# Graph attention row-scale step and capacity FFN start-up: vector-engine order, weight-load semaphores and scalar-engine exp placement

A Trainium2 kernel in raw Bass, reviewed for correctness before it was run.

## The reference

~~~python
import numpy as np
import jax
import jax.numpy as jnp
def _softmax(x, axis=-1):
    return jax.nn.softmax(x, axis=axis)
def _gelu(x):
    return jax.nn.gelu(x, approximate=True)
def _silu(x):
    return jax.nn.silu(x)
def _sigmoid(x):
    return jax.nn.sigmoid(x)
def _layernorm(x, axis=-1, eps=1e-05):
    m = jnp.mean(x, axis=axis, keepdims=True)
    v = jnp.var(x, axis=axis, keepdims=True)
    return (x - m) / jnp.sqrt(v + eps)
def _scatter_add(tgt, idx, src, axis=0):
    return tgt.at[idx].add(src)
def _segment_sum(src, seg, n):
    return jax.ops.segment_sum(src, seg, n)
kernel_name = 'mk_adj_ffn_d2_adj_r2_a63536'
def setup_inputs(seed: int=0):
    np.random.seed(seed)
    _w = jnp.asarray
    def _rec_inputs():
        import jax
        import jax.numpy as jnp
        _gk = jax.random.key(seed)
        x = -0.0002928 + 1 * jax.random.normal(jax.random.fold_in(_gk, 1), (3327, 256), jnp.float32)
        _a = jax.random.bernoulli(jax.random.fold_in(_gk, 2), 0.00480914, (3327, 3327))
        _af = _a.astype(jnp.float32)
        adj = _af
        return (x, adj)
    x, adj = _rec_inputs()
    def _L0_gnn_setup():
        import jax, jax.numpy as jnp
        import numpy as np
        IN_C, HID_C = (256, 256)
        ALPHA = 0.2
        N = 4096
        NEG_BIG = -9000000000000000.0
        key = jax.random.key(seed)
        k1, k2, k3, k4, k5, k6, k7 = jax.random.split(key, 7)
        h = jax.random.normal(k1, (N, IN_C), dtype=jnp.float32)
        adj = jax.random.randint(k2, (N, N), 0, 2).astype(jnp.float32)
        gain = np.sqrt(2.0 / (1.0 + ALPHA ** 2))
        lim_W = gain * np.sqrt(6.0 / (2 * IN_C + HID_C))
        W = jax.random.uniform(k3, (2 * IN_C, HID_C), jnp.float32, -lim_W, lim_W)
        lim_a = np.sqrt(1.0 / HID_C)
        a_w = jax.random.uniform(k4, (HID_C,), jnp.float32, -lim_a, lim_a)
        a_b = jax.random.uniform(k5, (), jnp.float32, -lim_a, lim_a)
        lim_fc = np.sqrt(1.0 / IN_C)
        fc_w = jax.random.uniform(k6, (IN_C, HID_C), jnp.float32, -lim_fc, lim_fc)
        fc_b = jax.random.uniform(k7, (HID_C,), jnp.float32, -lim_fc, lim_fc)
        return {'h': h, 'adj': adj, 'W': W, 'a_w': a_w, 'a_b': a_b, 'fc_w': fc_w, 'fc_b': fc_b}
    _L0_gnn_all = _L0_gnn_setup()
    _L0_gnn_in = {k: v for k, v in _L0_gnn_all.items() if k in ('W', 'a_w', 'a_b', 'fc_w', 'fc_b')}
    del _L0_gnn_all
    def _L0_ffn_setup():
        import jax, jax.numpy as jnp
        import numpy as np
        E = 64
        K = 2
        CAP = 256
        H = 256
        FFN = 1024
        B, S = (8, 2048)
        key = jax.random.key(seed)
        ks = jax.random.split(key, 6)
        hidden_states = jax.random.normal(ks[0], (B, S, H), dtype=jnp.float32)
        router_w = jax.random.normal(ks[1], (E, H), dtype=jnp.float32) * (0.01 / np.sqrt(H))
        w1 = jax.random.normal(ks[2], (FFN, H), dtype=jnp.float32) * (1.0 / np.sqrt(H))
        b1 = jnp.zeros((FFN,), dtype=jnp.float32)
        w2 = jax.random.normal(ks[3], (H, FFN), dtype=jnp.float32) * (1.0 / np.sqrt(FFN))
        b2 = jnp.zeros((H,), dtype=jnp.float32)
        return {'hidden_states': hidden_states, 'router_w': router_w, 'w1': w1, 'b1': b1, 'w2': w2, 'b2': b2}
    _L0_ffn_all = _L0_ffn_setup()
    _L0_ffn_in = {k: v for k, v in _L0_ffn_all.items() if k in ('router_w', 'w1', 'b1', 'w2', 'b2')}
    del _L0_ffn_all
    def _L1_gnn_setup():
        import jax, jax.numpy as jnp
        import numpy as np
        N = 8192
        F_IN = 256
        F_OUT = 256
        key = jax.random.key(seed)
        k = jax.random.split(key, 6)
        h = jax.random.normal(k[0], (N, F_IN), dtype=jnp.float32)
        adj = jax.random.uniform(k[1], (N, N), dtype=jnp.float32)
        W_neigh = jax.random.normal(k[2], (F_OUT, F_IN), dtype=jnp.float32) * (1.0 / np.sqrt(F_IN))
        b_neigh = jax.random.normal(k[3], (F_OUT,), dtype=jnp.float32) * 0.01
        W_self = jax.random.normal(k[4], (F_OUT, F_IN), dtype=jnp.float32) * (1.0 / np.sqrt(F_IN))
        b_self = jax.random.normal(k[5], (F_OUT,), dtype=jnp.float32) * 0.01
        return {'h': h, 'adj': adj, 'W_neigh': W_neigh, 'b_neigh': b_neigh, 'W_self': W_self, 'b_self': b_self}
    _L1_gnn_all = _L1_gnn_setup()
    _L1_gnn_in = {k: v for k, v in _L1_gnn_all.items() if k in ('W_neigh', 'b_neigh', 'W_self', 'b_self')}
    del _L1_gnn_all
    def _L1_ffn_setup():
        import jax, jax.numpy as jnp
        import numpy as np
        B, S, D, DFF, E, K = (4, 1024, 256, 512, 8, 2)
        key = jax.random.key(seed)
        ks = jax.random.split(key, 5)
        x = jax.random.normal(ks[0], (B, S, D), dtype=jnp.float32)
        Wg = jax.random.normal(ks[1], (D, E), dtype=jnp.float32) * 0.02
        bg = jnp.zeros((E,), dtype=jnp.float32)
        W1 = jax.random.normal(ks[2], (E, D, 2 * DFF), dtype=jnp.float32) * 0.02
        b1 = jnp.zeros((E, 2 * DFF), dtype=jnp.float32)
        W2 = jax.random.normal(ks[3], (E, DFF, D), dtype=jnp.float32) * 0.02
        b2 = jnp.zeros((E, D), dtype=jnp.float32)
        return {'x': x, 'Wg': Wg, 'bg': bg, 'W1': W1, 'b1': b1, 'W2': W2, 'b2': b2}
    _L1_ffn_all = _L1_ffn_setup()
    _L1_ffn_in = {k: v for k, v in _L1_ffn_all.items() if k in ('Wg', 'bg', 'W1', 'b1', 'W2', 'b2')}
    del _L1_ffn_all
    return {'x': x, 'adj': adj, 'L0_gnn_W': _L0_gnn_in['W'], 'L0_gnn_a_w': _L0_gnn_in['a_w'], 'L0_gnn_a_b': _L0_gnn_in['a_b'], 'L0_gnn_fc_w': _L0_gnn_in['fc_w'], 'L0_gnn_fc_b': _L0_gnn_in['fc_b'], 'L0_ffn_router_w': _L0_ffn_in['router_w'], 'L0_ffn_w1': _L0_ffn_in['w1'], 'L0_ffn_b1': _L0_ffn_in['b1'], 'L0_ffn_w2': _L0_ffn_in['w2'], 'L0_ffn_b2': _L0_ffn_in['b2'], 'L1_gnn_W_neigh': _L1_gnn_in['W_neigh'], 'L1_gnn_b_neigh': _L1_gnn_in['b_neigh'], 'L1_gnn_W_self': _L1_gnn_in['W_self'], 'L1_gnn_b_self': _L1_gnn_in['b_self'], 'L1_ffn_Wg': _L1_ffn_in['Wg'], 'L1_ffn_bg': _L1_ffn_in['bg'], 'L1_ffn_W1': _L1_ffn_in['W1'], 'L1_ffn_b1': _L1_ffn_in['b1'], 'L1_ffn_W2': _L1_ffn_in['W2'], 'L1_ffn_b2': _L1_ffn_in['b2']}
def reference(x, adj, L0_gnn_W, L0_gnn_a_w, L0_gnn_a_b, L0_gnn_fc_w, L0_gnn_fc_b, L0_ffn_router_w, L0_ffn_w1, L0_ffn_b1, L0_ffn_w2, L0_ffn_b2, L1_gnn_W_neigh, L1_gnn_b_neigh, L1_gnn_W_self, L1_gnn_b_self, L1_ffn_Wg, L1_ffn_bg, L1_ffn_W1, L1_ffn_b1, L1_ffn_W2, L1_ffn_b2):
    import jax
    import jax.numpy as jnp
    def _L0_gnn_ref(h, adj, W, a_w, a_b, fc_w, fc_b):
        import jax, jax.numpy as jnp
        import numpy as np
        IN_C, HID_C = (256, 256)
        ALPHA = 0.2
        N = 4096
        NEG_BIG = -9000000000000000.0
        Wh1 = h @ W[:IN_C]
        Wh2 = h @ W[IN_C:]
        s1 = Wh1 @ a_w
        s2 = Wh2 @ a_w
        e = s1[:, None] + s2[None, :] + a_b
        e = jnp.where(e >= 0, e, ALPHA * e)
        e = jnp.where(adj > 0, e, NEG_BIG)
        att = jax.nn.softmax(e, axis=1)
        return att @ (h @ fc_w + fc_b)
    def _L0_ffn_ref(hidden_states, router_w, w1, b1, w2, b2):
        import jax, jax.numpy as jnp
        import numpy as np
        E = 64
        K = 2
        CAP = 256
        H = 256
        FFN = 1024
        B, S = (8, 2048)
        orig_shape = hidden_states.shape
        x = hidden_states.reshape(-1, orig_shape[-1])
        T = x.shape[0]
        N = T * K
        logits = jnp.einsum('th,eh->te', x, router_w)
        probs_full = jax.nn.softmax(logits, axis=-1)
        probs, idx = jax.lax.top_k(probs_full, K)
        flat_e = idx.reshape(-1)
        flat_p = probs.reshape(-1)
        order = jnp.argsort(flat_e, stable=True)
        sorted_e = flat_e[order]
        counts = jnp.zeros((E,), jnp.int32).at[flat_e].add(1)
        offsets = jnp.concatenate([jnp.zeros((1,), jnp.int32), jnp.cumsum(counts)[:-1]])
        pos = jnp.arange(N, dtype=jnp.int32) - offsets[sorted_e]
        keep = pos < CAP
        slot = sorted_e * CAP + jnp.minimum(pos, CAP - 1)
        dest = jnp.where(keep, slot, E * CAP)
        tok = order // K
        buf = jnp.zeros((E * CAP + 1, x.shape[-1]), x.dtype).at[dest].set(x[tok])
        buf = buf[:-1]
        h = jax.nn.gelu(jnp.einsum('nh,fh->nf', buf, w1) + b1, approximate=False)
        y = jnp.einsum('nf,hf->nh', h, w2) + b2
        gate = jnp.where(keep, flat_p[order], 0.0)
        contrib = y[jnp.minimum(slot, E * CAP - 1)] * gate[:, None]
        out = jnp.zeros_like(x).at[tok].add(contrib)
        return out.reshape(orig_shape)
    def _L1_gnn_ref(h, adj, W_neigh, b_neigh, W_self, b_self):
        import jax, jax.numpy as jnp
        import numpy as np
        N = 8192
        F_IN = 256
        F_OUT = 256
        deg = jnp.sum(adj, axis=1, keepdims=True) + 1e-05
        adj_norm = adj / deg
        h_neigh = adj_norm @ h
        out = h_neigh @ W_neigh.T + b_neigh + h @ W_self.T + b_self
        return jax.nn.relu(out)
    def _L1_ffn_ref(x, Wg, bg, W1, b1, W2, b2):
        import jax, jax.numpy as jnp
        import numpy as np
        B, S, D, DFF, E, K = (4, 1024, 256, 512, 8, 2)
        n_experts = W1.shape[0]
        logits = jnp.einsum('bsd,de->bse', x, Wg) + bg
        topk_vals, topk_idx = jax.lax.top_k(logits, K)
        topk_w = jax.nn.softmax(topk_vals, axis=-1)
        one_hot = jax.nn.one_hot(topk_idx, n_experts, dtype=x.dtype)
        weights_per_expert = jnp.einsum('bske,bsk->bse', one_hot, topk_w)
        h = jnp.einsum('bsd,edf->bsef', x, W1) + b1
        a, g = jnp.split(h, 2, axis=-1)
        act = jax.nn.silu(a) * g
        expert_out = jnp.einsum('bsef,efd->bsed', act, W2) + b2
        return jnp.einsum('bse,bsed->bsd', weights_per_expert, expert_out)
    x = x + _L0_gnn_ref(_layernorm(x, axis=-1), adj, L0_gnn_W, L0_gnn_a_w, L0_gnn_a_b, L0_gnn_fc_w, L0_gnn_fc_b)
    x = x + _L0_ffn_ref(_layernorm(x, axis=-1)[None], L0_ffn_router_w, L0_ffn_w1, L0_ffn_b1, L0_ffn_w2, L0_ffn_b2)[0]
    x = x + _L1_gnn_ref(_layernorm(x, axis=-1), adj, L1_gnn_W_neigh, L1_gnn_b_neigh, L1_gnn_W_self, L1_gnn_b_self)
    x = x + _L1_ffn_ref(_layernorm(x, axis=-1)[None], L1_ffn_Wg, L1_ffn_bg, L1_ffn_W1, L1_ffn_b1, L1_ffn_W2, L1_ffn_b2)[0]
    return x
_drawn_inputs = setup_inputs
def setup_inputs(seed=0):
    import zlib
    import numpy as np
    out = dict(_drawn_inputs(seed))
    spreads = {'L0_ffn_b1': (0.0, 0.8),
     'L0_ffn_b2': (0.0, 0.8),
     'L1_ffn_bg': (0.0, 0.1),
     'L1_ffn_b1': (0.0, 0.8),
     'L1_ffn_b2': (0.0, 0.1)}
    factors = {'L0_ffn_router_w': 8.0,
     'L0_ffn_w1': 2.859,
     'L1_gnn_b_neigh': 8.0,
     'L1_gnn_b_self': 7.915,
     'L1_ffn_W1': 3.789,
     'L1_ffn_W2': 3.783}
    for name, (base, spread) in spreads.items():
        noise = np.random.default_rng([zlib.crc32(name.encode()), seed]).standard_normal(out[name].shape)
        drawn = base * np.exp(spread * noise) if base else spread * noise
        out[name] = jnp.asarray(drawn.astype(out[name].dtype))
    for name, factor in factors.items():
        out[name] = (out[name] * factor).astype(out[name].dtype)
    return out
~~~

## The kernel before

This version passed the check below.

Parts that the change does not touch are left out, as marked.

~~~python
from contextlib import ExitStack
import concourse.bass as bass
from concourse import mybir
ALU = mybir.AluOpType
ACT = mybir.ActivationFunctionType
AX_X = mybir.AxisListType.X
F32 = mybir.dt.float32
F16 = mybir.dt.float16
BF16 = mybir.dt.bfloat16
F8 = mybir.dt.float8e4
I32 = mybir.dt.int32
ds = bass.ds
P = 128
N = 3327
T = -(-N // P)
NP = T * P
D = 256
KD = D // P
EPS = 1e-5
ALPHA = 0.2
FAR = float(2 ** 53)
EDGE_SCALE = float(2 ** 126)
H_SCALE = float(2 ** 11)
P_SCALE = float(2 ** 15)
# ... lines 25 to 40 left out
def semaphores(nc, ctx):
    made = []
    def make(name):
        made.append(nc.alloc_semaphore(name))
# ... lines 45 to 54 left out
class RowNorm:
    def __init__(self, nc, ctx, make, name, stats):
        sb = lambda n: ctx.enter_context(nc.sbuf_tensor(f"{name}_{n}", [P, T], F32))
# ... lines 58 to 64 left out
    def finish(self, dve):
# ... lines 66 to 80 left out
        dve.wait_ge(self.std_done, 1)
        step(v.reciprocal(self.rstd[:, :], self.std[:, :]))
    def normalise(self, h, rows, t):
        return self.nc.vector.tensor_scalar(h, rows, self.mean[:, ds(t, 1)], self.rstd[:, ds(t, 1)],
# ... lines 85 to 92 left out
def attention_scores(nc, t, dram):
    with ExitStack() as ctx:
        sb = lambda n, s, d=F32: ctx.enter_context(nc.sbuf_tensor(n, s, d))
        sem = semaphores(nc, ctx)
        X, H, S1, S2row, ident = t["X"], t["H"], t["S1"], t["S2row"], t["ident"]
        WT = sb("WT", [P, KD, 2 * D])
# ... lines 99 to 101 left out
        U = sb("U", [P, 2 * D])
# ... lines 103 to 107 left out
        psU = ctx.enter_context(nc.psum_tensor("psU", [P, 2 * D], F32))
        psR = ctx.enter_context(nc.psum_tensor("psR", [P, 2, 512], F32))
        XG = [(0, 7), (7, 14), (14, 20), (20, T)]
# ... lines 111 to 189 left out
TG = [(0, 8), (8, 16), (16, 24), (24, T)]
NG = len(TG)
def graph_attention(nc, t, dram):
    with ExitStack() as ctx:
        sb = lambda n, s, d=F32: ctx.enter_context(nc.sbuf_tensor(n, s, d))
# ... lines 195 to 216 left out
        ps = lambda n, s: ctx.enter_context(nc.psum_tensor(n, s, F32))
# ... lines 218 to 235 left out
        FIRST, LAST, TOTAL = 4, T - 4, T + 3
# ... lines 237 to 258 left out
        def _(act):
# ... lines 260 to 276 left out
            def sloped_exp(t, u):
                act.wait_ge(straight_ready, t + 1)
                nc.scalar.activation(score[u][:, 0:N], score[u][:, 0:N], ACT.Exp, bias=sloped[u][:, :],
                                     scale=ALPHA).then_inc(sloped_ready, 1)
            def iteration(t, u):
                if live(t + 1):
                    straight_exp(t + 1, 1 - u)
# ... lines 284 to 302 left out
            no_edge(2, 0)
            steps(act, iteration, FIRST, LAST, TOTAL)
        @block.vector
        def _(dve):
# ... lines 307 to 337 left out
            def invert_total(t, u):
                dve.wait_ge(probs_ready, t + 1)
                nc.vector.reciprocal(rtotal[:, ds(t, 1)], total[u][:, :]).then_inc(scale_ready, 1)
            def row_scale(t, u):
                dve.wait_ge(scale_ready, 2 * t + 1)
                nc.vector.tensor_scalar(rscale[:, ds(t, 1)], rtotal[:, ds(t, 1)], 1.0 / (H_SCALE * P_SCALE), None,
# ... lines 344 to 346 left out
                dve.wait_ge(acc_ready, t + 1)
                wait(dve, agg_turned, t - 1)
                nc.vector.tensor_scalar(agg[u][:, :], acc[u][:, 0:D], rscale[:, ds(t, 1)], None,
                                        ALU.mult).then_inc(agg_ready, 1)
            def add_projection(t):
                dve.wait_ge(biased, t + 1)
                dve.wait_ge(fc_ready, t + 1)
                nc.vector.tensor_tensor(X[:, t, :], psF[:, 0:D], X[:, t, :], ALU.add).then_inc(x_ready, 1)
            def row_stats(t):
                dve.wait_ge(x_ready, t + 1)
                nc.vector.bn_stats(stats[:, t, :], X[:, t, :]).then_inc(stats_done, 1)
            def iteration(t, u):
                if live(t + 2):
                    masked(t + 2, u)
                if live(t - 2):
                    aggregate(t - 2, u)
                if live(t - 3):
                    add_projection(t - 3)
                if live(t):
                    lo(t, u, 0)
                if live(t - 3):
                    row_stats(t - 3)
                if live(t + 2):
                    shift(t + 2, u)
                if live(t):
                    lo(t, u, 1)
                if live(t + 2):
                    leak(t + 2, u)
                if live(t + 2):
                    exp_biases(t + 2, u)
                if live(t + 1):
                    combine(t + 1, 1 - u)
                if live(t):
                    lo(t, u, 2)
                    lo(t, u, 3)
                if live(t + 1):
                    invert_total(t + 1, 1 - u)
                if live(t + 1):
                    row_scale(t + 1, 1 - u)
            for t, u in ((0, 0), (1, 1)):
                masked(t, u)
                shift(t, u)
                leak(t, u)
                exp_biases(t, u)
            combine(0, 0)
            invert_total(0, 0)
            row_scale(0, 0)
            dve.wait_ge(w_in, 32)
            steps(dve, iteration, FIRST, LAST, TOTAL)
        @block.tensor
        def _(pe):
            def turn(t, u, g):
                a, b = TG[g]
                if g == 0:
                    pe.wait_ge(probs_ready, t + 1)
                wait(pe, hi_ready, NG * t + g - 1)
                wait(pe, lo_ready, NG * t + g - 1)
                for j in range(a, b):
                    mm = nc.tensor.transpose(psT[g % 2][:, (j - a) * P:(j - a + 1) * P],
                                             probs[u][:, j * P:(j + 1) * P], ident[:, :])
                mm.then_inc(turned, 1)
            def products(t, u, g):
# ... lines 409 to 418 left out
                if g == NG - 1:
                    mm.then_inc(acc_ready, 1)
            def iteration(t, u):
                if live(t):
                    turn(t, u, 0)
# ... lines 424 to 449 left out
            pe.wait_ge(pad_set, 4)
            steps(pe, iteration, FIRST, LAST, TOTAL)
def normalised_projection(nc, t, name, w_dram, width, out, bias=None, HT=None, H=None, after=None):
    with ExitStack() as ctx:
# ... lines 454 to 457 left out
        h = [ctx.enter_context(nc.sbuf_tensor(f"{name}_h{u}", [P, D], F32)) for u in range(2)]
        h_done = sem("h_done")
        W = ctx.enter_context(nc.sbuf_tensor(name + "_W", [P, KD, width], F32))
        hT = [ctx.enter_context(nc.sbuf_tensor(f"{name}_hT{u}", [P, KD, P], F32)) for u in range(2)]
        psT = [ctx.enter_context(nc.psum_tensor(f"{name}_psT{u}", [P, 512], F32)) for u in range(2)]
        psO = [ctx.enter_context(nc.psum_tensor(f"{name}_psO{u}", [P, 512], F32)) for u in range(2)]
# ... lines 464 to 466 left out
        if bias is not None:
            bias_sb = ctx.enter_context(nc.sbuf_tensor(name + "_bias", [P, 2, width], F32))
# ... lines 469 to 550 left out
class TopTwo:
    def __init__(self, nc, ctx, name, E):
        sb = lambda n, s, d=F32: ctx.enter_context(nc.sbuf_tensor(f"{name}_{n}", s, d))
        self.nc, self.E = nc, E
        self.descending = sb("descending", [P, E])
        self.score = sb("score", [P, T, E])
        self.rest = sb("rest", [P, T, E])
        self.rank = sb("rank", [P, T])
        self.best = [sb(f"best{k}", [P, T]) for k in range(2)]
        self.one_hot = [sb(f"one_hot{k}", [P, T, E]) for k in range(2)]
    def steps(self, step, logits):
        nc, E, v = self.nc, self.E, self.nc.vector
        full = [P, T, E]
        for k in range(2):
            src = logits if k == 0 else self.rest
            step(v.tensor_reduce(self.best[k][:, :], src[:, :, :], AX_X, ALU.max))
            step(v.tensor_tensor(self.score[:, :, :], src[:, :, :], wide(self.best[k][:, :], full), ALU.is_equal))
            step(v.tensor_tensor(self.score[:, :, :], self.score[:, :, :],
                                 self.descending[:, :].unsqueeze(1).to_broadcast(full), ALU.mult))
            step(v.tensor_reduce(self.rank[:, :], self.score[:, :, :], AX_X, ALU.max))
            step(v.tensor_tensor(self.one_hot[k][:, :, :], self.score[:, :, :], wide(self.rank[:, :], full),
                                 ALU.is_equal))
            if k == 0:
                step(v.scalar_tensor_tensor(self.rest[:, :, :], self.one_hot[0][:, :, :], -FAR * FAR,
                                            logits[:, :, :], ALU.mult, ALU.add))
E0 = 64
CAP = 256
F0 = 1024
MF = F0 // P
CH = 256
NCH = NP // CH
RC = 4
E1 = 8
F1 = 512
KF = F1 // P
NS = (2 * NP - E1) // P + E1
SLOT_TILES = E1 * T
W_PEAK = float(2 ** 14)
assert NS * P >= 2 * NP
assert NP % CH == 0 and T * E0 % RC == 0 and T * E0 // RC <= 512
def capacity_ffn(nc, t, dram):
    with ExitStack() as ctx:
        sb = lambda n, s, d=F32: ctx.enter_context(nc.sbuf_tensor(n, s, d))
        sem = semaphores(nc, ctx)
        X, HT, L = t["X"], t["HT"], t["L0"]
        w1 = sb("w1", [P, KD, F0])
        w2 = sb("w2", [P, MF, D])
        b1 = sb("b1", [P, MF])
        b2 = sb("b2", [P, D])
        G = [sb(f"G{u}", [P, MF, CH]) for u in range(2)]
        Y = sb("Y", [P, T, D])
        top = TopTwo(nc, ctx, "r0", E0)
        chosen = sb("chosen", [P, T, E0], F16)
        before = sb("before", [P, T, E0])
        sums = [sb(f"sums{k}", [P, T, E0]) for k in range(2)]
        tri = sb("tri", [P, P], F16)
        ones = sb("ones16", [P, P], F16)
        z, rz, e2, gate, held = (sb(n, [P, T]) for n in ("z", "rz", "e2", "gate", "held"))
        share = [sb(f"share{k}", [P, T]) for k in range(2)]
        ps = lambda n, s: ctx.enter_context(nc.psum_tensor(n, s, F32))
        psH = [ps(f"psH{u}", [P, 512]) for u in range(2)]
        psY = [ps(f"psY{u}", [P, 512]) for u in range(2)]
        psC = ps("psC", [P, RC, 512])
        w_in, r_in = sem("c_w"), sem("c_r")
        hidden, active, y_done, y_copied = sem("c_hidden"), sem("c_active"), sem("c_y"), sem("c_ycp")
        chain, chosen_ready, counted, before_ready, exp_in, exp_out = (sem("c_chain"), sem("c_chosen"), sem("c_counted"),
                                                               sem("c_before"), sem("c_expin"), sem("c_expout"))
        stats_done = sem("c_stats")
        biased, x_ready = sem("c_biased"), sem("c_x")
        stage = [sb(f"stage{u}", [P, KD * 2 * F1]) for u in range(2)]
        parts = [sb(f"parts{u}", [P, KD, 2, 2 * F1], F16) for u in range(2)]
        peak = [sb(f"peak{u}", [P, 1]) for u in range(2)]
        peaks = [sb(f"peaks{u}", [P, P]) for u in range(2)]
        top_peak, guarded, rpeak, w_scale = (sb(n, [P, 1]) for n in ("top_peak", "guarded", "rpeak", "w_scale"))
        stage_in = [sem(f"c_stage{u}") for u in range(2)]
        peak_in = [sem(f"c_peaks{u}") for u in range(2)]
        parts_stored = [sem(f"c_stored{u}") for u in range(2)]
        peak_ready, peak_waits, peak_out, scaled = sem("c_peak"), sem("c_peak_waits"), sem("c_peak_out"), sem("c_scaled")
        parts_hi, parts_ready = sem("c_parts_hi"), sem("c_parts")
        block = ctx.enter_context(nc.Block())
        W = T * E0 // RC
        @block.sync
        def _(sp):
            sp.dma_start(top.descending[:, :], dram["desc0"]).then_inc(r_in, 16)
            sp.dma_start(tri[:, :], dram["tri"]).then_inc(r_in, 16)
            sp.dma_start(ones[:, :], dram["ones"]).then_inc(r_in, 16)
            sp.dma_start(w1[:, :, :], dram["w1T"].rearrange("(k p) n -> p k n", p=P)).then_inc(w_in, 16)
            sp.dma_start(w2[:, :, :], dram["w2T"].rearrange("(k p) n -> p k n", p=P)).then_inc(w_in, 16)
            sp.dma_start(b1[:, :], dram["b1c"]).then_inc(w_in, 16)
            sp.dma_start(b2[:, :], dram["b2"]).then_inc(w_in, 16)
            def weights(e, u):
                if not isinstance(e, int) or e < E1:
                    wait(sp, parts_ready, e - 1)
                    sp.dma_start(stage[u][:, :], dram["eW1"][:, ds(e, 1), :].rearrange("p e n -> p (e n)")
                                 ).then_inc(stage_in[u], 16)
                if not isinstance(e, int) or e > 0:
                    sp.wait_ge(parts_ready, e)
                    sp.dma_start(dram["w1_parts"][:, ds(e - 1, 1), :].rearrange("p e n -> p (e n)"),
                                 parts[1 - u][:, :, :, :].rearrange("p k h n -> p (k h n)")
                                 ).then_inc(parts_stored[1 - u], 16)
            steps(sp, weights, 2, E1, E1 + 1)
            sp.wait_ge(r_in, 48)
            sp.wait_ge(w_in, 64)
            for u in range(2):
                sp.wait_ge(parts_stored[u], 8 * E1)
        @block.gpsimd
        def _(pool):
            def share_peak(e, u):
                settled(pool, peak_waits, (peak_ready, e + 1))
                pool.dma_start(dram["peaks"][ds(e, 1), :].rearrange("e p -> p e"), peak[u][:, :]).then_inc(peak_out, 16)
                settled(pool, peak_waits, (peak_out, 16 * (e + 1)))
                pool.dma_start(peaks[u][:, :], dram["peaks"][ds(e, 1), :].to_broadcast([P, P])).then_inc(peak_in[u], 16)
            steps(pool, share_peak, 2, E1, E1)
        @block.tensor
        def _(pe):
            def hidden_part(c, u, m):
                b = m // 2
                if m % 2 == 0:
                    wait(pe, active, MF * c + m - 2)
                for k in range(KD):
                    mm = nc.tensor.matmul(psH[b % 2][:, (m % 2) * CH:(m % 2 + 1) * CH], w1[:, k, m * P:(m + 1) * P],
                                          HT[:, k, ds(c * CH, CH)], start=(k == 0), stop=(k == KD - 1))
                mm.then_inc(hidden, 1)
            def output_part(c, u, s):
                pe.wait_ge(active, MF * (c + 1))
                wait(pe, y_copied, 2 * c + s - 1)
                for m in range(MF):
                    mm = nc.tensor.matmul(psY[s][:, 0:D], G[u][:, m, s * P:(s + 1) * P], w2[:, m, :],
                                          start=(m == 0), stop=(m == MF - 1))
                mm.then_inc(y_done, 1)
            def iteration(c, u):
                if not isinstance(c, int) or c < NCH:
                    for m in range(MF):
                        hidden_part(c, u, m)
                if not isinstance(c, int) or c > 0:
                    for s in range(2):
                        output_part(c - 1, 1 - u, s)
            pe.wait_ge(w_in, 64)
            iteration(0, 0)
            iteration(1, 1)
            iteration(2, 0)
            iteration(3, 1)
            pe.wait_ge(r_in, 48)
            pe.wait_ge(chosen_ready, 1)
            for stationary in (tri, ones):
                if stationary is ones:
                    pe.wait_ge(before_ready, 1)
                for c in range(RC):
                    flat = chosen[:, :, :].rearrange("p t e -> p (t e)")
                    mm = nc.tensor.matmul(psC[:, c, 0:W], stationary[:, :], flat[:, c * W:(c + 1) * W],
                                          start=True, stop=True)
                mm.then_inc(counted, 1)
            with pe.Fori(4, NCH - 2, 2) as c:
                for u in range(2):
                    iteration(c + u, u)
            for c in range(NCH - 1, NCH + 1):
                iteration(c, c % 2)
        @block.scalar
        def _(act):
            def iteration(c, u):
                for m in range(MF):
                    act.wait_ge(hidden, MF * c + (m // 2 + 1) * 2)
                    if m == 0:
                        wait(act, y_done, 2 * (c - 1))
                    nc.scalar.activation(G[u][:, m, :], psH[m // 2 % 2][:, (m % 2) * CH:(m % 2 + 1) * CH], ACT.Gelu,
                                         bias=b1[:, m:m + 1]).then_inc(active, 1)
            def take(c):
                for s in range(2):
                    act.wait_ge(y_done, 2 * c + s + 1)
                    nc.scalar.copy(Y[:, c * 2 + s, :], psY[s][:, 0:D]).then_inc(y_copied, 1)
            act.wait_ge(exp_in, 1)
            nc.scalar.activation(top.rest[:, :, :], top.rest[:, :, :], ACT.Exp).then_inc(exp_out, 1)
            act.wait_ge(exp_in, 2)
            nc.scalar.activation(e2[:, :], held[:, :], ACT.Exp).then_inc(exp_out, 1)
            act.wait_ge(w_in, 64)
            iteration(0, 0)
            iteration(1, 1)
            take(0)
            with act.Fori(2, NCH - 2, 2) as c:
                for u in range(2):
                    iteration(c + u, u)
                    take(c + u - 1)
            iteration(NCH - 1, (NCH - 1) % 2)
            take(NCH - 2)
            take(NCH - 1)
        @block.vector
        def _(dve):
            v = nc.vector
            step = Chain(dve, chain)
            full = [P, T, E0]
            dve.wait_ge(r_in, 48)
            top.steps(step, L)
            step(v.tensor_tensor(top.score[:, :, :], top.one_hot[0][:, :, :], top.one_hot[1][:, :, :], ALU.add))
            v.tensor_copy(chosen[:, :, :], top.score[:, :, :]).then_inc(chosen_ready, 1)
            v.tensor_tensor(top.rest[:, :, :], L[:, :, :], wide(top.best[0][:, :], full),
                            ALU.subtract).then_inc(exp_in, 1)
            v.tensor_tensor(held[:, :], top.best[1][:, :], top.best[0][:, :], ALU.subtract).then_inc(exp_in, 1)
            dve.wait_ge(exp_out, 2)
            step(v.tensor_reduce(z[:, :], top.rest[:, :, :], AX_X, ALU.add))
            step(v.reciprocal(share[0][:, :], z[:, :]))
            step(v.tensor_tensor(share[1][:, :], e2[:, :], share[0][:, :], ALU.mult))
            def peak_of(e, u):
                dve.wait_ge(stage_in[u], 8 * (e - u) + 16)
                v.tensor_reduce(peak[u][:, :], stage[u][:, :], AX_X, ALU.max,
                                apply_absolute_value=True).then_inc(peak_ready, 1)
            def split(e, u):
                dve.wait_ge(peak_in[u], 8 * (e - u) + 16)
                v.tensor_reduce(top_peak[:, :], peaks[u][:, :], AX_X, ALU.max).then_inc(scaled, 1)
                dve.wait_ge(scaled, 5 * e + 1)
                v.tensor_scalar(guarded[:, :], top_peak[:, :], 1e-30, None, ALU.max).then_inc(scaled, 1)
                dve.wait_ge(scaled, 5 * e + 2)
                v.tensor_scalar(t["w_unscale"][:, ds(e, 1)], guarded[:, :], 1.0 / (W_PEAK * H_SCALE), None,
                                ALU.mult).then_inc(scaled, 1)
                v.reciprocal(rpeak[:, :], guarded[:, :]).then_inc(scaled, 1)
                dve.wait_ge(scaled, 5 * e + 4)
                v.tensor_scalar(w_scale[:, :], rpeak[:, :], W_PEAK, None, ALU.mult).then_inc(scaled, 1)
                dve.wait_ge(scaled, 5 * e + 5)
                if not isinstance(e, int) or e > 1:
                    dve.wait_ge(parts_stored[u], 8 * (e - 2 - u) + 16)
                rows = stage[u][:, :].rearrange("p (k n) -> p k n", k=KD)
                v.tensor_scalar(parts[u][:, :, 0, :], rows, w_scale[:, :], None, ALU.mult).then_inc(parts_hi, 1)
                dve.wait_ge(parts_hi, e + 1)
                v.scalar_tensor_tensor(parts[u][:, :, 1, :], rows, w_scale[:, :], parts[u][:, :, 0, :], ALU.mult,
                                       ALU.subtract).then_inc(parts_ready, 1)
            def weights(e, u):
                if not isinstance(e, int) or e > 0:
                    split(e - 1, 1 - u)
                if not isinstance(e, int) or e < E1:
                    peak_of(e, u)
            for e in range(4):
                weights(e, e % 2)
            dve.wait_ge(counted, 1)
            flat = lambda x: x[:, :, :].rearrange("p t e -> p (t e)").rearrange("p (c w) -> p c w", c=RC)
            v.tensor_copy(flat(before), psC[:, :, 0:W]).then_inc(before_ready, 1)
            dve.wait_ge(counted, 2)
            step(v.tensor_copy(flat(sums[0]), psC[:, :, 0:W]))
            a, b, reach = sums[0], sums[1], 1
            while reach < T:
                step(v.tensor_copy(b[:, 0:reach, :], a[:, 0:reach, :]))
                step(v.tensor_tensor(b[:, reach:T, :], a[:, reach:T, :], a[:, 0:T - reach, :], ALU.add))
                a, b, reach = b, a, 2 * reach
            step(v.tensor_tensor(before[:, 1:T, :], before[:, 1:T, :], a[:, 0:T - 1, :], ALU.add))
            for k in range(2):
                step(v.tensor_tensor(top.score[:, :, :], before[:, :, :], top.one_hot[k][:, :, :], ALU.mult))
                step(v.tensor_reduce(held[:, :], top.score[:, :, :], AX_X, ALU.add))
                step(v.scalar_tensor_tensor(share[k][:, :], held[:, :], float(CAP), share[k][:, :], ALU.is_lt,
                                            ALU.mult))
            step(v.tensor_tensor(gate[:, :], share[0][:, :], share[1][:, :], ALU.add))
            def residual(i):
                dve.wait_ge(y_copied, i + 1)
                v.tensor_tensor(Y[:, i, :], Y[:, i, :], b2[:, :], ALU.add).then_inc(biased, 1)
                dve.wait_ge(biased, i + 1)
                v.scalar_tensor_tensor(X[:, i, :], Y[:, i, :], gate[:, ds(i, 1)], X[:, i, :], ALU.mult,
                                       ALU.add).then_inc(x_ready, 1)
                dve.wait_ge(x_ready, i + 1)
                v.bn_stats(t["stats"][:, i, :], X[:, i, :]).then_inc(stats_done, 1)
            dve.wait_ge(w_in, 64)
            RES = 3
            with dve.Fori(4, E1 - 1, 2) as e:
                for u in range(2):
                    weights(e + u, u)
                    for n in range(RES):
                        residual((e + u - 4) * RES + n)
            weights(E1, E1 % 2)
            with dve.Fori((E1 - 4) * RES, T) as i:
                residual(i)
def tile_pairs(eng, body, first, last, total):
    for t in range(0, first, 2):
        body(t)
    with eng.Fori(first, last - 1, 2) as t:
        body(t)
    for t in range(last, total, 2):
        body(t)
def mean_aggregation(nc, t, dram):
    with ExitStack() as ctx:
        sb = lambda n, s, d=F32: ctx.enter_context(nc.sbuf_tensor(n, s, d))
# ... lines 827 to 846 left out
        descending, region = sb("descending", [P, 2, E1]), sb("region", [P, 2, E1])
        logits, score, rest, place = (sb(n, [P, 2, E1]) for n in ("logits", "score", "rest", "place"))
        rank = sb("rank", [P, 2])
        placed = sb("placed", [P, 2, 2, E1])
# ... lines 851 to 853 left out
        ps = lambda n: ctx.enter_context(nc.psum_tensor(n, [P, 512], F32))
# ... lines 855 to 872 left out
        FIRST, LAST, TOTAL = 6, T, T + 6
# ... lines 874 to 998 left out
        def _(dve):
# ... lines 1000 to 1004 left out
            def aggregate(t, u):
                dve.wait_ge(acc_ready, t + 1)
                v.tensor_scalar(degree[u][:, :], acc[u][:, D:D + 1], EPS, None, ALU.add).then_inc(deg_ready, 1)
                dve.wait_ge(deg_ready, t + 1)
                v.reciprocal(rdegree[u][:, :], degree[u][:, :]).then_inc(rdeg_ready, 1)
                dve.wait_ge(rdeg_ready, t + 1)
                wait(dve, turned, t - 1)
# ... lines 1012 to 1022 left out
            def row_norm(i):
# ... lines 1024 to 1031 left out
                dve.wait_ge(std_ready, i + 2)
                v.reciprocal(rstd[:, ds(i, 2)], std[:, :]).then_inc(rstd_ready, 2)
                dve.wait_ge(rstd_ready, 2 * i + 4)
                wait(dve, h_turned, i)
                for u in range(2):
                    normalise(h[u], i + u).then_inc(h_ready, 1)
            STEPS = 10
            def two_best(i):
# ... lines 1040 to 1050 left out
                for k in range(2):
                    src = (logits, rest)[k]
                    largest, hot = best[:, k, ds(i, 2)], one_hot[:, k, ds(i, 2), :]
                    step(v.tensor_reduce(largest, src[:, :, :], AX_X, ALU.max))
                    step(v.tensor_tensor(score[:, :, :], src[:, :, :], wide(largest, pair), ALU.is_equal))
                    step(v.tensor_tensor(score[:, :, :], score[:, :, :], descending[:, :, :], ALU.mult))
                    step(v.tensor_reduce(rank[:, :], score[:, :, :], AX_X, ALU.max))
                    if k == 0:
                        step(v.tensor_tensor(hot, score[:, :, :], wide(rank[:, :], pair), ALU.is_equal))
                        v.scalar_tensor_tensor(rest[:, :, :], hot, -FAR * FAR, logits[:, :, :], ALU.mult,
                                               ALU.add).then_inc(chain, 1)
                        dve.wait_ge(chain, at + 6)
# ... lines 1063 to 1069 left out
            def write_slots(i):
# ... lines 1071 to 1083 left out
                for k in range(2):
                    v.tensor_reduce(slot_f[:, k, ds(i, 2)], placed[:, k, :, :], AX_X, ALU.add).then_inc(placed_ready, 1)
                dve.wait_ge(placed_ready, 3 * i + 6)
                v.tensor_copy(slot_i[:, :, :], slot_f[:, :, ds(i, 2)]).then_inc(rows_ready, 2)
# ... lines 1088 to 1115 left out
def expert_ffn(nc, t, dram):
    with ExitStack() as ctx:
        sb = lambda n, s, d=F32: ctx.enter_context(nc.sbuf_tensor(n, s, d))
        sem = semaphores(nc, ctx)
        W1, ident, ones = t["W1"], t["ident"], t["ones"]
        W2 = sb("W2", [P, E1, KF, D])
        one_hot, best, slot_f, slots, share = t["one_hot"], t["best"], t["slot_f"], t["slots"], t["share"]
        expert, source = sb("expert", [P, NS], I32), sb("source", [P, NS], I32)
        limits, over = sb("limits", [P, E1, T]), sb("over", [P, E1, T])
# ... lines 1125 to 1131 left out
        gap, grown, denominator = sb("gap", [P, T]), sb("odds", [P, T]), sb("denominator", [P, T])
        b1 = sb("eb1", [P, E1, 2 * F1])
        b2 = sb("eb2", [P, E1, D])
        xs = [sb(f"xs{u}", [P, D]) for u in range(2)]
# ... lines 1136 to 1142 left out
        ps = lambda n, w: ctx.enter_context(nc.psum_tensor(n, [P, w], F32))
# ... lines 1144 to 1158 left out
        FIRST, LAST, TOTAL = 4, NS - 3 + (NS - 1) % 2, NS + 3
# ... lines 1160 to 1164 left out
        def _(sp):
            for to, name in ((limits, "limits"), (tile_no, "tile_no"), (region, "region_e"), (tile_f, "tile_f")):
                sp.dma_start(to[...], dram[name]).then_inc(c_in, 16)
            sp.dma_start(b1[:, :, :], dram["eb1"]).then_inc(b_in, 16)
            sp.wait_ge(tables_ready, 2)
            def load(s, u):
# ... lines 1171 to 1185 left out
        def _(pe):
            def turn_rows(s, u):
# ... lines 1188 to 1191 left out
                mm.then_inc(x_turned, 1)
            def iteration(s, u):
                if live(s):
                    e = tile_expert(pe, s)
# ... lines 1196 to 1226 left out
            turn_rows(0, 0)
            steps(pe, iteration, FIRST, LAST, TOTAL)
        @block.scalar
        def _(act):
            def rows_back(s, u):
                act.wait_ge(x_turned, s + 1)
                wait(act, h_ready, s - 1)
                nc.scalar.activation(xT_hi[u][:, :, :].rearrange("p k n -> p (k n)"), psX[:, 0:D], ACT.Copy,
                                     scale=H_SCALE).then_inc(hi_ready, 1)
            def iteration(s, u):
                if live(s + 1):
                    rows_back(s + 1, 1 - u)
# ... lines 1239 to 1252 left out
            rows_back(0, 0)
            steps(act, iteration, FIRST, LAST, TOTAL)
            act.wait_ge(W2_in, 16)
            act.wait_ge(b2_in, 16)
        @block.vector
        def _(dve):
            v = nc.vector
            def rows_lo(s, u):
                dve.wait_ge(hi_ready, s + 1)
                wait(dve, h_ready, s - 1)
                v.scalar_tensor_tensor(xT_lo[u][:, :, :].rearrange("p k n -> p (k n)"), psX[:, 0:D], H_SCALE,
                                       xT_hi[u][:, :, :].rearrange("p k n -> p (k n)"), ALU.mult,
                                       ALU.subtract).then_inc(lo_ready, 1)
            def iteration(s, u):
                if live(s):
                    e = tile_expert(dve, s)
                    dve.wait_ge(h_ready, s + 1)
                    wait(dve, act_ready, s - 1)
                    v.scalar_tensor_tensor(hb[u][:, :], psH[u][:, :], t["w_unscale"][:, ds(e, 1)], b1[:, e, :], ALU.mult,
                                           ALU.add).then_inc(hb_ready, 1)
                if live(s + 1):
# ... lines 1274 to 1291 left out
            step(v.tensor_tensor(over[:, :, :], wide(totals[:, :], [P, E1, T]), limits[:, :, :], ALU.is_gt))
            step(v.tensor_reduce(tiles[:, :], over[:, :, :], AX_X, ALU.add))
            step(v.tensor_copy(ends[0][:, :], tiles[:, :]))
            a, b, reach = ends[0], ends[1], 1
# ... lines 1296 to 1299 left out
            step(v.tensor_tensor(passed[:, :, :], tile_no[:, :, :],
                                 a[:, :].unsqueeze(1).to_broadcast([P, NS, E1]), ALU.is_ge))
            step(v.tensor_reduce(expert_f[:, :], passed[:, :, :], AX_X, ALU.add))
            step(v.tensor_scalar(expert_f[:, :], expert_f[:, :], float(E1 - 1), None, ALU.min))
            v.tensor_copy(expert[:, :], expert_f[:, :]).then_inc(tables_ready, 1)
            step(v.tensor_scalar(move[:, :], tiles[:, :], -1.0, float(T), ALU.mult, ALU.add))
            step(v.tensor_tensor(passed[:, :, :], passed[:, :, :],
                                 move[:, :].unsqueeze(1).to_broadcast([P, NS, E1]), ALU.mult))
            step(v.tensor_reduce(shift[:, :], passed[:, :, :], AX_X, ALU.add))
            step(v.tensor_tensor(shift[:, :], shift[:, :], tile_f[:, :], ALU.add))
            step(v.tensor_scalar(shift[:, :], shift[:, :], float(SLOT_TILES - 1), None, ALU.min))
# ... lines 1311 to 1313 left out
            dve.wait_ge(b_in, 16)
            steps(dve, iteration, FIRST, LAST, TOTAL)
            step(v.tensor_tensor(base[:, :], a[:, :], tiles[:, :], ALU.subtract))
            step(v.scalar_tensor_tensor(base[:, :], base[:, :], float(P), region[:, :], ALU.mult, ALU.subtract))
            for k in range(2):
                step(v.tensor_tensor(moved[:, :, :], one_hot[:, k, :, :],
                                     base[:, :].unsqueeze(1).to_broadcast([P, T, E1]), ALU.mult))
                step(v.tensor_reduce(offset[:, :], moved[:, :, :], AX_X, ALU.add))
                step(v.tensor_tensor(offset[:, :], offset[:, :], slot_f[:, k, :], ALU.add))
                step(v.tensor_copy(slots[k][:, :], offset[:, :]))
            dve.wait_ge(grown_ready, 1)
            step(v.tensor_scalar(denominator[:, :], grown[:, :], 1.0, None, ALU.add))
            step(v.reciprocal(share[0][:, :], denominator[:, :]))
            step(v.tensor_tensor(share[1][:, :], grown[:, :], share[0][:, :], ALU.mult))
def combine_and_store(nc, t, dram, out):
    with ExitStack() as ctx:
        sem = semaphores(nc, ctx)
        X, slots, share = t["X"], t["slots"], t["share"]
        results = ctx.enter_context(nc.sbuf_tensor("results", [P, T, 2, D], F32))
        groups = [(n, min(n + 4, T)) for n in range(0, T, 4)]
# ... lines 1334 to 1344 left out
        def _(dve):
            for n in range(T):
# ... lines 1347 to 1349 left out
                for k in range(2):
                    nc.vector.scalar_tensor_tensor(X[:, n, :], results[:, n, k, :], share[k][:, n:n + 1], X[:, n, :],
                                                   ALU.mult, ALU.add).then_inc(added if k == 0 else done, 1)
                    if k == 0:
# ... lines 1354 to 1361 left out
def gnn_program(nc, dram, out):
    with ExitStack() as ctx:
        sb = lambda n, s, d=F32: ctx.enter_context(nc.sbuf_tensor(n, s, d))
        t = {"X": sb("X", [P, T, D]), "ident": sb("ident", [P, P]), "stats": sb("stats", [P, T, 6])}
        with ExitStack() as att:
            t["H"] = att.enter_context(nc.sbuf_tensor("H", [P, T, 2 * D], F16))
            sa = lambda n, s, d=F32: att.enter_context(nc.sbuf_tensor(n, s, d))
# ... lines 1369 to 1373 left out
        with ExitStack() as ffn:
            t["HT"] = ffn.enter_context(nc.sbuf_tensor("HT", [P, KD, NP], F32))
            t["L0"] = ffn.enter_context(nc.sbuf_tensor("L0", [P, T, E0], F32))
            normalised_projection(nc, t, "r0p", dram["rwT"], E0, t["L0"], HT=t["HT"])
            capacity_ffn(nc, t, dram)
        t["slots"] = [sb(f"slots{k}", [P, T], I32) for k in range(2)]
        t["share"] = [sb(f"part{k}", [P, T]) for k in range(2)]
        t["one_hot"] = sb("one_hot", [P, 2, T, E1])
        t["best"] = sb("best", [P, 2, T])
# ... lines 1383 to 1385 left out
        t["W1_in"] = ctx.enter_context(nc.semaphore("W1_in"))
        t["adj_in"] = [ctx.enter_context(nc.semaphore(f"adjT_in{u}")) for u in range(2)]
        with ExitStack() as experts:
            t["W1"] = experts.enter_context(nc.sbuf_tensor("W1", [P, E1, KD, 2, 2 * F1], F16))
            with ExitStack() as agg:
                t["H"] = agg.enter_context(nc.sbuf_tensor("H2", [P, T, 2 * D + 2], F16))
                t["own"] = agg.enter_context(nc.sbuf_tensor("own", [P, T, D], F32))
                t["adjTf"] = [agg.enter_context(nc.sbuf_tensor(f"adjTf{u}", [P, NP], F32)) for u in range(2)]
# ... lines 1394 to 1396 left out
                normalised_projection(nc, t, "self", dram["WsT"], D, t["own"], bias=(dram["b_self"], dram["b_neigh"]),
                                      H=t["H"], after=first_tiles)
# ... lines 1399 to 1401 left out
def kernel(**inputs):
# ... lines 1403 to 1410 left out
    arrays = {
# ... lines 1412 to 1422 left out
        "ones": np.ones((P, P), np.float16),
        "w1T": flip(a["L0_ffn_w1"]),
        "w2T": flip(a["L0_ffn_w2"]),
        "b1c": flip(a["L0_ffn_b1"].reshape(MF, P)),
        "b2": full(a["L0_ffn_b2"], (P, D)),
        "WsT": flip(a["L1_gnn_W_self"]),
# ... lines 1429 to 1447 left out
    dram = {k: nc.dram_tensor(k + "_dram", v.shape, mybir.dt.from_np(v.dtype), kind="ExternalInput").ap()
            for k, v in arrays.items()}
    for name, tiles in (("slot_rows", SLOT_TILES), ("slot_out", NS)):
        dram[name] = nc.dram_tensor(name, (tiles * P, D), F32, kind="Internal").ap()
    dram["w1_parts"] = nc.dram_tensor("w1_parts", (P, E1, KD * 2 * 2 * F1), F16, kind="Internal").ap()
    dram["peaks"] = nc.dram_tensor("peaks", (E1, P), F32, kind="Internal").ap()
    out = nc.dram_tensor("out_dram", (N, D), F32, kind="ExternalOutput").ap()
# ... lines 1455 to 1458 left out
~~~

## The change

The change removes stalls in two phases. In `graph_attention`, `row_scale` moves from directly behind `invert_total` into the next iteration, behind `masked`, so the vector engine has work while the reciprocal completes. In `capacity_ffn`, the first-layer weights and bias get their own semaphore and are loaded earlier, so PE and ACT can start the first hidden chunks sooner. The router's exponentials run after those chunks, and the vector engine handles four expert-weight steps before it needs their result.

~~~diff
--- before.py
+++ after.py
@@ -357,8 +357,10 @@
                 nc.vector.bn_stats(stats[:, t, :], X[:, t, :]).then_inc(stats_done, 1)
             def iteration(t, u):
                 if live(t + 2):
                     masked(t + 2, u)
+                if live(t):
+                    row_scale(t, u)
                 if live(t - 2):
                     aggregate(t - 2, u)
                 if live(t - 3):
                     add_projection(t - 3)
@@ -380,18 +382,15 @@
                     lo(t, u, 2)
                     lo(t, u, 3)
                 if live(t + 1):
                     invert_total(t + 1, 1 - u)
-                if live(t + 1):
-                    row_scale(t + 1, 1 - u)
             for t, u in ((0, 0), (1, 1)):
                 masked(t, u)
                 shift(t, u)
                 leak(t, u)
                 exp_biases(t, u)
             combine(0, 0)
             invert_total(0, 0)
-            row_scale(0, 0)
             dve.wait_ge(w_in, 32)
             steps(dve, iteration, FIRST, LAST, TOTAL)
         @block.tensor
         def _(pe):
@@ -610,9 +609,9 @@
         ps = lambda n, s: ctx.enter_context(nc.psum_tensor(n, s, F32))
         psH = [ps(f"psH{u}", [P, 512]) for u in range(2)]
         psY = [ps(f"psY{u}", [P, 512]) for u in range(2)]
         psC = ps("psC", [P, RC, 512])
-        w_in, r_in = sem("c_w"), sem("c_r")
+        w1_in, w_in, r_in = sem("c_w1"), sem("c_w"), sem("c_r")
         hidden, active, y_done, y_copied = sem("c_hidden"), sem("c_active"), sem("c_y"), sem("c_ycp")
         chain, chosen_ready, counted, before_ready, exp_in, exp_out = (sem("c_chain"), sem("c_chosen"), sem("c_counted"),
                                                                sem("c_before"), sem("c_expin"), sem("c_expout"))
         stats_done = sem("c_stats")
@@ -631,13 +630,13 @@
         W = T * E0 // RC
         @block.sync
         def _(sp):
             sp.dma_start(top.descending[:, :], dram["desc0"]).then_inc(r_in, 16)
+            sp.dma_start(w1[:, :, :], dram["w1T"].rearrange("(k p) n -> p k n", p=P)).then_inc(w1_in, 16)
+            sp.dma_start(b1[:, :], dram["b1c"]).then_inc(w1_in, 16)
             sp.dma_start(tri[:, :], dram["tri"]).then_inc(r_in, 16)
             sp.dma_start(ones[:, :], dram["ones"]).then_inc(r_in, 16)
-            sp.dma_start(w1[:, :, :], dram["w1T"].rearrange("(k p) n -> p k n", p=P)).then_inc(w_in, 16)
             sp.dma_start(w2[:, :, :], dram["w2T"].rearrange("(k p) n -> p k n", p=P)).then_inc(w_in, 16)
-            sp.dma_start(b1[:, :], dram["b1c"]).then_inc(w_in, 16)
             sp.dma_start(b2[:, :], dram["b2"]).then_inc(w_in, 16)
             def weights(e, u):
                 if not isinstance(e, int) or e < E1:
                     wait(sp, parts_ready, e - 1)
@@ -649,9 +648,9 @@
                                  parts[1 - u][:, :, :, :].rearrange("p k h n -> p (k h n)")
                                  ).then_inc(parts_stored[1 - u], 16)
             steps(sp, weights, 2, E1, E1 + 1)
             sp.wait_ge(r_in, 48)
-            sp.wait_ge(w_in, 64)
+            sp.wait_ge(w_in, 32)
             for u in range(2):
                 sp.wait_ge(parts_stored[u], 8 * E1)
         @block.gpsimd
         def _(pool):
@@ -684,10 +683,11 @@
                         hidden_part(c, u, m)
                 if not isinstance(c, int) or c > 0:
                     for s in range(2):
                         output_part(c - 1, 1 - u, s)
-            pe.wait_ge(w_in, 64)
+            pe.wait_ge(w1_in, 32)
             iteration(0, 0)
+            pe.wait_ge(w_in, 32)
             iteration(1, 1)
             iteration(2, 0)
             iteration(3, 1)
             pe.wait_ge(r_in, 48)
@@ -717,16 +717,16 @@
             def take(c):
                 for s in range(2):
                     act.wait_ge(y_done, 2 * c + s + 1)
                     nc.scalar.copy(Y[:, c * 2 + s, :], psY[s][:, 0:D]).then_inc(y_copied, 1)
+            act.wait_ge(w1_in, 32)
+            iteration(0, 0)
+            iteration(1, 1)
+            take(0)
             act.wait_ge(exp_in, 1)
             nc.scalar.activation(top.rest[:, :, :], top.rest[:, :, :], ACT.Exp).then_inc(exp_out, 1)
             act.wait_ge(exp_in, 2)
             nc.scalar.activation(e2[:, :], held[:, :], ACT.Exp).then_inc(exp_out, 1)
-            act.wait_ge(w_in, 64)
-            iteration(0, 0)
-            iteration(1, 1)
-            take(0)
             with act.Fori(2, NCH - 2, 2) as c:
                 for u in range(2):
                     iteration(c + u, u)
                     take(c + u - 1)
@@ -744,12 +744,8 @@
             v.tensor_copy(chosen[:, :, :], top.score[:, :, :]).then_inc(chosen_ready, 1)
             v.tensor_tensor(top.rest[:, :, :], L[:, :, :], wide(top.best[0][:, :], full),
                             ALU.subtract).then_inc(exp_in, 1)
             v.tensor_tensor(held[:, :], top.best[1][:, :], top.best[0][:, :], ALU.subtract).then_inc(exp_in, 1)
-            dve.wait_ge(exp_out, 2)
-            step(v.tensor_reduce(z[:, :], top.rest[:, :, :], AX_X, ALU.add))
-            step(v.reciprocal(share[0][:, :], z[:, :]))
-            step(v.tensor_tensor(share[1][:, :], e2[:, :], share[0][:, :], ALU.mult))
             def peak_of(e, u):
                 dve.wait_ge(stage_in[u], 8 * (e - u) + 16)
                 v.tensor_reduce(peak[u][:, :], stage[u][:, :], AX_X, ALU.max,
                                 apply_absolute_value=True).then_inc(peak_ready, 1)
@@ -778,8 +774,12 @@
                 if not isinstance(e, int) or e < E1:
                     peak_of(e, u)
             for e in range(4):
                 weights(e, e % 2)
+            dve.wait_ge(exp_out, 2)
+            step(v.tensor_reduce(z[:, :], top.rest[:, :, :], AX_X, ALU.add))
+            step(v.reciprocal(share[0][:, :], z[:, :]))
+            step(v.tensor_tensor(share[1][:, :], e2[:, :], share[0][:, :], ALU.mult))
             dve.wait_ge(counted, 1)
             flat = lambda x: x[:, :, :].rearrange("p t e -> p (t e)").rearrange("p (c w) -> p c w", c=RC)
             v.tensor_copy(flat(before), psC[:, :, 0:W]).then_inc(before_ready, 1)
             dve.wait_ge(counted, 2)
@@ -803,9 +803,9 @@
                 v.scalar_tensor_tensor(X[:, i, :], Y[:, i, :], gate[:, ds(i, 1)], X[:, i, :], ALU.mult,
                                        ALU.add).then_inc(x_ready, 1)
                 dve.wait_ge(x_ready, i + 1)
                 v.bn_stats(t["stats"][:, i, :], X[:, i, :]).then_inc(stats_done, 1)
-            dve.wait_ge(w_in, 64)
+            dve.wait_ge(w_in, 32)
             RES = 3
             with dve.Fori(4, E1 - 1, 2) as e:
                 for u in range(2):
                     weights(e + u, u)
~~~

## The check

The check is the build for the chip, then a run in the instruction-level simulator with its race detector on. The run must end, and the outputs must be finite and agree with the reference within bounds. The ways it can end:

A. it passes
B. a data race: two accesses to the same memory (SBUF, PSUM or DRAM) that nothing orders, a PSUM bank conflict among them
C. a semaphore race: a wait that different increments can meet, or an increment or clear that is not ordered with a wait and can change what the wait sees
D. deadlock or hang: instructions wait on each other for ever, whether the build finds the cycle, the simulator stops, or the run times out
E. NaN or inf turns up in an output or on the way
F. wrong values: finite, but they differ from the reference by more than the check allows
G. a read of memory that was never written or still holds another tile's data, or an access out of bounds
H. the build refuses the kernel: no space, an operand or instruction that the hardware rules do not allow, or a check of the builder such as low-precision accumulation
I. the chip stops the program with an error

## The review, before the run

**`scale_ready`.** `invert_total(t)` adds one and `row_scale(t)` waits for `2 * t + 1`.
- The prologue now leaves the count at 1. Iteration 0 runs `masked(2)`, then `row_scale(0)` (wait 1, count 2), and ends with `invert_total(1)` (count 3). Iteration 1 waits for 3.
- The order of increments is unchanged: invert 0, scale 0, invert 1, scale 1. All of them are on DVE.
- T = 26, FIRST = 4, LAST = 22, TOTAL = 29. `row_scale` runs for t = 0..25 under `live(t)`. `invert_total` runs once in the prologue and then for t + 1 = 1..25. The counts match.

**`rscale` and `rtotal`.** Columns are indexed by t, so no slot is reused. `aggregate(t - 2)` reads the column written two iterations earlier. The `row_scale(t - 1)` wait for 2t − 1 in the previous iteration already covers that write.

**`total[u]`.** `combine(t + 1, 1 - u)` in iteration t reuses the buffer that `invert_total(t - 1)` read. That read is confirmed by `row_scale(t - 1)`'s wait in iteration t − 1, still ahead of the overwrite.

**`masked(t + 2, u)`** no longer follows `row_scale(t)`'s wait. Any reuse of `score[u]` after `combine(t)` is still covered, because `invert_total(t)` keeps `dve.wait_ge(probs_ready, t + 1)` at the end of iteration t − 1. The one danger is a left-out wait inside `masked` for `scale_ready` ≥ 2t + 2, which would now hang. Nothing `masked` plausibly touches needs `rscale`.

**Load semaphores.** `w1_in` gets w1 and b1, 32 in total. `w_in` gets w2 and b2, 32. `r_in` gets three loads, 48. Every wait is for the full total, so no partial DMA count can satisfy one.
- PE chunk 0 has only `hidden_part` (`c > 0` is false) and uses w1. `pe.wait_ge(w_in, 32)` precedes `iteration(1, 1)`, whose `output_part(0)` first reads w2.
- ACT reads only b1 and waits for `w1_in`.
- DVE reads b2 after `w_in` 32.
- No 64 is left in this function. SP does not wait for `w1_in`, but both consumers do before the block ends. `peak_in` is already left that way by its issuer.

**ACT order and deadlock.** ACT runs chunks 0 and 1, then `take(0)`, then waits for `exp_in`.
- `take(0)` needs `y_done` 2, which PE's `iteration(1, 1)` supplies once `active` reaches 8. PE's hidden chunk 1 needs `active` up to 12, and ACT supplies 16 first.
- PE then stalls in chunk 2 at m = 4, which needs `active` 18, until ACT passes the exponentials.
- `exp_in` comes from DVE's `top.steps`, which needs only `r_in` and L. No cycle closes.
- DVE's `weights(0..3)` depend on SP and Pool only. `exp_out` is therefore reached, and then `counted`, which needs PE through chunk 3 and ACT in its loop.

**Exponential buffers.** DVE writes `top.rest` and `held`, `exp_in` orders ACT, and `dve.wait_ge(exp_out, 2)` still precedes the read of `rest` and `e2` and the later overwrite of `held`. Between them, the weight steps touch only `stage`, `peak`, `peaks`, `top_peak`, `guarded`, `rpeak`, `w_scale`, `parts` and `w_unscale`. None of these aliases the router's tensors. `share` is written before the rank test uses it.

**Other same-engine hazards.** `chosen` reads `top.score`, whose next overwrite comes after the moved `step` calls and after `counted`. `Chain` counts follow program order, and no step entered a loop.

**PSUM.** The `psH`, `psY` and `psC` waits are untouched. `y_copied` ≥ 1 for `output_part(1)` is met by `take(0)`.

**Numerics and build.** The same operations run on the same operands. Extra Gelu/Exp table switches cost only time. One more semaphore makes 28 in this function, against the 256 on the core (Trainium skill, main page), of which some are reserved.

Least trusted place: `row_scale` behind `masked`, because the body of `masked` is not shown.

Chances: A 94%, B 2%, C 1%, D 1.5%, E 0.3%, F 0.5%, G 0.3%, H 0.3%, I 0.1%.
Forecast: A

## The result

The version passed the check.

## Which parts matter

Each of these was run through the same check:

- the change without its part at lines 635 to 653 (from `sp.dma_start(tri[:, :], dram["tri"]).then_inc(r_in, 16)`) of the kernel before: deadlocked ("DeadlockException: Deadlock detected! / simulate(): machine quiescent with 43 timeline(s) still parked — deadlock: /   core 0 I-2744: parked on SemWait { wait: SyncWait { sync_type: semaphore, id: 122, ant_name: Some("c_peak"), wait_mode: sem_ge_reg, wait_value: None, wait_reg: Some("Pool_tmp_2741") }, receive_overhead_ns: 8 }")
- the change without its part at lines 688 to 721 (from `pe.wait_ge(w_in, 64)`) of the kernel before: deadlocked ("DeadlockException: Deadlock detected! / simulate(): machine quiescent with 52 timeline(s) still parked — deadlock: /   core 0 I-2744: parked on SemWait { wait: SyncWait { sync_type: semaphore, id: 122, ant_name: Some("c_peak"), wait_mode: sem_ge_reg, wait_value: None, wait_reg: Some("Pool_tmp_2741") }, receive_overhead_ns: 8 }")

## Why

The version passes. The two runs with a part left out decide only the semaphore split in `capacity_ffn`. The rest is read from the code.

**Load semaphores.** SP puts w1 and b1 on `w1_in` (2 × 16 = 32), and w2 and b2 on `w_in` (32). Every shown wait on these two asks for the full total, so no partial DMA count can meet one. The DMA page of the Trainium skill says an intermediate count does not tell which bytes have landed.

**SP part left out: deadlocked.** All four loads are then back on `w_in`, and nothing increments `w1_in`.
- In code order, ACT's `act.wait_ge(w1_in, 32)` stands before both `exp_in` waits and both Exp activations. PE is held by its own `pe.wait_ge(w1_in, 32)`.
- DVE runs `weights(0)` to `weights(3)`, which is `peak_of` four times, so `peak_ready` is 4. Next comes `dve.wait_ge(exp_out, 2)`. The fifth `peak_of` lies behind it, in the later loop.
- Pool's `share_peak(e, u)` asks for `peak_ready` at `e + 1`, so e = 4 needs 5.
- Pool therefore waits for DVE, DVE for ACT's Exp, and ACT for a semaphore with no increment. The printed waiter, on `c_peak` with a Pool register, fits e = 4.

**PE/ACT part left out: deadlocked.** `pe.wait_ge(w_in, 64)` is back, while SP now adds only 32.
- PE never reaches the matmuls that increment `counted`.
- In code order DVE's `dve.wait_ge(counted, 1)` also stands after four weight steps and before the fifth `peak_of`. Pool parks at the same count.
- The range ends where ACT's new lines go in, and the matching deletions lie a few lines further on. How much of ACT's order was restored is therefore not settled. PE's wait alone is enough to hang.

**w2.** `iteration(0, 0)` on PE has no `output_part`, since `c > 0` is false. `pe.wait_ge(w_in, 32)` stands before `iteration(1, 1)`, the first reader of w2. One iteration later it would leave that read without a wait on the load (not run).

**Exponentials behind Gelu.** ACT needs `hidden` up to 16 and `y_done` 2 before it reaches `exp_in`.
- PE's chunk 1 needs `active` 12 at most, and ACT supplies 16.
- PE's chunk 2 stops at m = 4, which needs 18, until ACT enters its loop.
- `exp_in` comes from DVE after `top.steps`, which waits only for `r_in` and its own chain.

So no cycle closes. Had the Exp calls gone behind ACT's loop, the loop would need `hidden` for chunk 4. PE gives that only after `before_ready`, which DVE signals only after `exp_out`. That would hang (not run).

**Buffers between.** `dve.wait_ge(exp_out, 2)` still stands ahead of the reads of `top.rest` and `e2`. The weight steps moved in front of it touch only `stage`, `peak`, `peaks`, `parts` and their scale tiles.

**`row_scale`.** The prologue leaves `scale_ready` at 1 and `row_scale(0)` waits for 1. The end of iteration 0 makes it 3, which `row_scale(1)` wants. The 26 inversions and 26 scalings alternate in the same order as before. Dropping the prologue call without the new call in the iteration would leave `row_scale(0)` out, and the count one short from tile 1 on (not run).

**Not settled.** No run isolates the `row_scale` move or DVE's moved `exp_out` wait. The bodies of `masked`, `settled` and `steps`, and the start of `aggregate`, are left out above. No run printed here shows whether the kernel became faster.

## On a chip

The pass does not say whether the earlier start pays for itself: ACT now runs Gelu, then Exp, then Gelu again, and the Trainium skill's page "ScalarE: Activation LUTs" puts every switch to a different table set at about 2.66 µs. The order of the calls is in the code; no timing and no chip run is shown.

## The review in hindsight

The forecast was right. The deciding step was the engine-by-engine trace of the new ACT order: "`exp_in` comes from DVE's `top.steps`, which needs only `r_in` and L. No cycle closes." The line "No 64 is left in this function" also matters, because the run that put PE's 64 back deadlocked.

One argument is weaker than stated. For the read of `rscale`, the review says that `row_scale(t - 1)`'s wait "in the previous iteration already covers that write". That fails for the last tile. `aggregate(25)` runs in iteration 27, and the cover would be `row_scale(26)`, which is not live by the review's own range of 0..25. `row_scale(25)` raises `scale_ready` to 52, and the largest wait shown in that loop is 51.

The order for that tile must come from something else, perhaps a wait in the omitted lines at the start of `aggregate`. The version before the change had the same last-tile gap in the shown `scale_ready` waits, so the move does not create it.

The review never said what would follow if one side of the semaphore split were missing. Both runs show the hang first printed at Pool's `c_peak` wait, far from the load semaphore.

## What to carry to other kernels

When a load semaphore is split in two, recount the increments of each half and change every wait on every engine together: restoring either the loads or the PE/ACT part alone deadlocked here. The printed waiter may sit on an unrelated semaphore, so walk back from it in code order to the wait that nothing can meet. When work moves ahead of a cross-engine wait, trace what that work needs from each engine. When an ordering argument leans on the neighbouring loop step, test it on the last tile, where that step may no longer run.
